# A change to a kernel

A Trainium2 kernel in raw Bass. Each change is traced through the code before it is run; then its result is given, and at the end why.

## The inputs

From the reference program:

~~~python
kernel_name = 'mk_gnn_preln_d4_gnn_r32_7f8534'
~~~

The reference program's inputs, by name, type and shape:

~~~text
x: float32 [3125, 256]
src: int32 [50000]
dst: int32 [50000]
edge_weight: float32 [50000]
L0_gnn_eps: float32 [1]
L0_gnn_W1: float32 [256, 256]
L0_gnn_b1: float32 [256]
L0_gnn_g1: float32 [256]
L0_gnn_be1: float32 [256]
L0_gnn_W2: float32 [256, 256]
L0_gnn_b2: float32 [256]
L0_gnn_g2: float32 [256]
L0_gnn_be2: float32 [256]
L1_gnn_W1: float32 [256, 256]
L1_gnn_b1: float32 [256]
L1_gnn_W2: float32 [512, 256]
L1_gnn_b2: float32 [256]
L1_gnn_Wl: float32 [512, 256]
L1_gnn_bl: float32 [256]
L1_gnn_root_idx: int32 [128]
L2_gnn_W: float32 [256, 256]
L2_gnn_b: float32 [256]
L3_gnn_W1: float32 [256, 1024]
L3_gnn_att_src1: float32 [4, 256]
L3_gnn_att_dst1: float32 [4, 256]
L3_gnn_b1: float32 [1024]
L3_gnn_gn_w: float32 [1024]
L3_gnn_gn_b: float32 [1024]
L3_gnn_gn_ms: float32 [1024]
L3_gnn_W2: float32 [1024, 256]
L3_gnn_att_src2: float32 [1, 256]
L3_gnn_att_dst2: float32 [1, 256]
L3_gnn_b2: float32 [256]
~~~

## The kernel

This version passes the check below. Parts that the changes do not touch are left out, as marked.

~~~python
from contextlib import ExitStack
import concourse.bass as bass
from concourse import mybir
ALU = mybir.AluOpType
ACT = mybir.ActivationFunctionType
F32 = mybir.dt.float32
BF16 = mybir.dt.bfloat16
I32 = mybir.dt.int32
U32 = mybir.dt.uint32
U16 = mybir.dt.uint16
AX_X = mybir.AxisListType.X
N = 3125
Q = 125
NB = N // Q
D = 256
KT = D // 128
E = 50000
EC = E // Q
HEADS = 4
WIDE = HEADS * D
CT = WIDE // 128
ROWS = NB * 128
SC = 8
NSC = EC // SC
EA = 4
# ... lines 26 to 31 stand in the diff
TRASH = ROWS * ROW
HALF = [(0, 13), (13, 12)]
COLS = [nj * Q for j0, nj in HALF]
CHUNKS = [[(0, 4 * Q), (4 * Q, 4 * Q), (8 * Q, 4 * Q), (12 * Q, Q)], [(0, 4 * Q), (4 * Q, 4 * Q), (8 * Q, 4 * Q)]]
MGROUPS = [[(0, 4), (4, 4), (8, 4), (12, 1)], [(0, 4), (4, 4), (8, 4)]]
# ... lines 37 to 40 left out
PB = NB // PARTS
PW = PB * Q
# ... lines 43 to 45 left out
    slot, width, count, prior = [], [], [], []
# ... lines 47 to 75 left out
class Chain:
# ... lines 77 to 80 left out
    def mark(self, ins):
        self.n += 1
        ins.then_inc(self.sem, 1)
    def join(self, but=0):
# ... lines 85 to 96 left out
def gnn_stack(nc, x, src, dst, edge_weight, eps0, W01, b01, g01, be01, W02, b02, g02, be02,
              W11, b11, W12, b12, Wl1, bl1, root_idx, W2, b2, W31, as31, ad31, b31, gnw, gnb, gnms,
              W32, as32, ad32, b32, out):
    with ExitStack() as ctx:
        sems = {}
        def S(name):
            if name not in sems:
                sems[name] = ctx.enter_context(nc.semaphore(name))
            return sems[name]
        def sb(name, shape, dt=F32):
# ... lines 107 to 117 left out
        X = sb("X", [128, NB, D])
        H = sb("H", [128, NB, D])
        B = sb("B", [128, NB * D])
        Fb = sb("Fb", [128, KT * N])
        R = sb("R", [128, 4 * N])
        PT = sb("PT", [128, 4 * 4 * Q])
# ... lines 124 to 126 left out
        Xf, Hf = [t[:, :, :].rearrange("p j f -> p (j f)") for t in (X, H)]
# ... lines 128 to 132 left out
        WSTF = [R[:, 16 * PW:20 * PW], B[:, 2816:2816 + 4 * PW]]
        CSTF = [PT[:, 0:2 * PW], B[:, 0:2 * PW]]
# ... lines 135 to 154 left out
        w01, w02, w11 = [wA[:, k * KT * D:(k + 1) * KT * D].rearrange("p (k n) -> p k n", k=KT) for k in range(3)]
# ... lines 156 to 170 left out
        ident = sb("ident", [128, 128])
        ones = sb("ones", [128, 128])
        small = sb("small", [128, 40])
# ... lines 174 to 187 left out
        iota = ag[:, :, :].rearrange("p a f -> p (a f)")[:, 0:4 * Q]
# ... lines 189 to 199 left out
        idx_i = sb("idx_i", [128, 1], I32)
        trash = sb("trash", [128, 2, SC])
        trash_i = sb("trash_i", [128, 2 * SC], I32)
        span = sb("span", [128, 4])
        S0 = 2816 + 4 * PW
        spans = B[:, S0:S0 + 4 * ECC]
# ... lines 206 to 211 stand in the diff
        wgt_c = Fb[0:ECC, 2 * CW:3 * CW]
# ... lines 213 to 219 stand in the diff
        vals = Fb[0:Q, 7 * CW + 3 * EC:7 * CW + 5 * EC].bitcast(BF16).rearrange("p (c t) -> p c t", t=4)
        key_u = w31[:, 0, 0:EC].bitcast(U32)
        val = w31[:, 1, 0:2 * EC].rearrange("p (c t) -> p c t", t=2)
        bmax = sb("bmax", [128, 1])
        bmin = sb("bmin", [128, 1])
        bminf = PT[:, 900:900 + NMG]
        tnum = PT[:, 1000:1000 + NMG]
        rsel = PT[:, 0:len(PG) * NMG].rearrange("p (g t) -> p g t", g=len(PG))
        rneedf = sb("rneedf", [128, len(PG)])
# ... lines 229 to 235 stand in the diff
        TRI = R[0:Q, M0:M0 + CW]
        TW = [R[0:Q, M0 + CW + i * (W // 2):M0 + CW + (i + 1) * (W // 2)].bitcast(BF16) for i in range(SC)]
        att1 = [B[:, 0:WIDE], B[:, WIDE:2 * WIDE]]
        att2 = [B[:, 2 * WIDE:2 * WIDE + D], B[:, 2 * WIDE + D:2 * WIDE + 2 * D]]
        att_junk = B[:, 2 * WIDE + 2 * D:2 * WIDE + 3 * D]
        ps = ctx.enter_context(nc.psum_tensor("ps", [128, 8, 512], F32))
# ... lines 242 to 325 left out
        base, total = {}, 0
# ... lines 327 to 353 left out
        denQ = PT[:, LW:LW + 3 * Q]
        def den_span(k):
            return (0, 0) if k < DPE else (0, COLS[k % 2])
        def den_adds(q):
            k, j = divmod(q, NB)
            return sum(NB for i in range(k) if den_span(i)[1]) + (j if k < STEPS + 2 and den_span(k)[1] else 0)
# ... lines 360 to 366 stand in the diff
        LNAT = 9
        WLOADS = 25
        def lnpart(l, half):
            return l if l < 2 else 2 * l - 2 + half
        NCHH = [(HALF[h][0] * Q + o, w) for h in range(2) for o, w in CHUNKS[h]]
        colb = sb("colb", [128, 2 * KT])
        @block.sync
        def _(sp):
# ... lines 375 to 391 stand in the diff
                if i < NB:
                    sp.dma_start(flat[i], zero).then_inc(S(f"zeroed{i % ZQ}"), 16)
            def pair_load(i):
                g, part = PUNITS[i]
                j0, nb = PG[g]
                if part == 0:
                    windows = sp.value_load(rneed[0:1, g:g + 1], min_val=1, max_val=NMG)
                    sp.wait_ge(S("rounds_done"), windows)
                    sp.sem_inc(S("begun"), 1)
# ... lines 401 to 405 left out
                sp.dma_start(pair_rows_at(i)[:, 0:nb, :, :],
                             pair_rows[j0:j0 + nb, :, part * PW:(part + 1) * PW, :].rearrange("m p c t -> p m c t"))\
                    .then_inc(S(f"prow{SLOT[i]}"), 16)
            sp.wait_ge(S("merged"), NSC)
# ... lines 410 to 416 left out
            for k, a in enumerate((as32, ad32)):
                sp.dma_start(att2[k], a.rearrange("h c -> (h c)").partition_broadcast(128)).then_inc(w_in, 16)
            for k, v in enumerate((b11, b12, bl1, b2, b32)):
                sp.dma_start(bcs[:, k, :], v.partition_broadcast(128)).then_inc(w_in, 16)
# ... lines 421 to 433 left out
            for k, a in enumerate((as31, ad31)):
                sp.dma_start(att1[k], a.rearrange("h c -> (h c)").partition_broadcast(128)).then_inc(S("att_in"), 16)
            sp.wait_ge(S("tr_pe"), NTR)
            sp.wait_ge(S("deg_done"), len(PUNITS))
            for q in range(4 * NB):
                k, j = divmod(q, NB)
                c0, w = HALF[k % 2][0] * Q, COLS[k % 2]
                if q >= TS:
                    sp.wait_ge(S("l12_pe"), q - TS + 1)
                sp.dma_start(TL[q % TS][:, 0:w], wt_d[j, :, c0:c0 + w]).then_inc(S(f"t_in{q % TS}"), 16)
            for q in range(4 * NB, 6 * NB):
                k, j = divmod(q, NB)
                c0, w = HALF[k % 2][0] * Q, COLS[k % 2]
# ... lines 447 to 449 left out
                sp.dma_start(C16[n % CS][:, 0:w], ct_d[j, :, c0:c0 + w]).then_inc(S(f"c16_in{n % CS}"), 16)
# ... lines 451 to 481 left out
            for q in range(STEPS * NB):
# ... lines 483 to 493 left out
                if q in XAT:
                    x0, x1 = XAT[q]
                    for p0, p1 in PART:
                        sp.dma_start(x_d[p0:p1, x0:x1], Xf[p0:p1, x0:x1]).then_inc(S("x_out"), 16)
# ... lines 498 to 518 left out
            for c in range(WS, len(WCH)):
                sp.wait_ge(S("ring_pe"), base["z3"] + WBLK[c - WS + 1])
                wide_load(c)
            sp.wait_ge(S("hmax"), 2 * NB)
            sp.wait_ge(S("ring_pe"), base["z3"] + NB)
# ... lines 524 to 526 left out
            for q in range(STEPS * NB + LCR, (STEPS + 2) * NB):
# ... lines 528 to 532 left out
                if q - STEPS * NB in XAT:
                    x0, x1 = XAT[q - STEPS * NB]
                    for p0, p1 in PART:
                        sp.dma_start(Xf[p0:p1, x0:x1], x_d[p0:p1, x0:x1]).then_inc(S("x_back"), 16)
            out_v = out.rearrange("(j p) f -> p j f", p=Q)
            for i in range(NB):
                sp.wait_ge(S("x_final"), i + 1)
                sp.dma_start(out_v[:, i, :], X[0:Q, i, :]).then_inc(S("stored"), 16)
            sp.wait_ge(S("stored"), 16 * NB)
        @block.gpsimd
        def _(pool):
            g = nc.gpsimd
            link = Chain(pool, S("pool_chain"))
# ... lines 546 to 555 stand in the diff
                   allow_small_or_imprecise_dtypes=True).then_inc(S("pool_consts"), 1)
            g.iota(landed[0:1, :], pattern=[[32, NMG // LAND], [0, LAND]], base=0, channel_multiplier=0,
# ... lines 558 to 563 stand in the diff
                pool.wait_ge(S(f"first_two{k % LAND}"), 32 * (k // LAND + 1))
# ... lines 565 to 571 stand in the diff
                    pool.wait_ge(S("zero_ok"), blocks)
                    pool.sem_inc(S("begun"), 1)
                elif k == ZREG:
# ... lines 575 to 585 stand in the diff
                    pool.sem_inc(S("begun"), 1)
                    pool.wait_ge(S(f"last_two{(k - 1) % LAND}"), one)
                    pool.sem_inc(S("begun"), 1)
                    two = pool.value_load(rwait[0:1, 1, k - 2:k - 1], min_val=32, max_val=32 * (NMG // LAND))
                    pool.wait_ge(S(f"last_two{(k - 2) % LAND}"), two)
                    pool.sem_inc(S("begun"), 1)
                for n, i in enumerate(ORDER):
                    if n == 2 and k >= 2:
                        last_two(k - 2)
                        pool.sem_inc(S("rounds_done"), 1)
                    if n == 3 and k:
                        first_two(k - 1)
                    c = k * MG + i
                    pool.indirect_dma_start(pairs, bass.IndirectOffsetOnAxis(ap=key_u[:, c:c + 1], axis=0),
                                            val[:, c, :], None, compute_op=ALU.add)\
                        .then_inc(S(f"{'first' if n < 2 else 'last'}_two{k % LAND}"), 16)
            for k in range(NMG - 2, NMG):
                first_two(k)
                last_two(k)
                pool.sem_inc(S("rounds_done"), 1)
# ... lines 606 to 629 left out
            def den_back(p, a):
                w = COLS[p % 2]
                pool.wait_ge(S(f"den_sum{a}"), 16 * sum_count((p + 1) * NB + a))
                if a == 0:
                    pool.wait_ge(S("aux_full"), aux0[p - 1] + first_of(p - 1) + 1 if p else sum(PRE))
                    pool.dma_start(PT[:, 8 * Q:w], den_d[0][p % 2]).then_inc(S("den_back"), 16)
                    return
                pool.wait_ge(S("den_back"), 32 * p + 16)
                pool.dma_start(PT[:, 8 * Q:w], den_d[1][p % 2], accum_op=ALU.add).then_inc(S("den_back"), 16)
            pool.wait_ge(S("aux_pe"), NAUX)
            g.memset(R[96:128, 0:TR * LW], 0.0).then_inc(S("rows_clear"), 1)
# ... lines 641 to 654 left out
        def _(pe):
            mm = nc.tensor.matmul
            def ring_wait(name, n):
                if n >= 4 or (n == 0 and base[name]):
                    pe.wait_ge(S("ring_ev"), base[name] + max(n - 3, 0))
# ... lines 660 to 664 left out
            def feature_product(name, w, inp, ready=None):
                n = 0
                for m, (n0, nn) in enumerate(NCH):
                    if ready:
                        pe.wait_ge(S(ready), KT * (m + 1))
                    for c in range(KT):
                        ring_wait(name, n)
                        for k in range(KT):
                            last = mm(ps[:, n % 4, 0:nn], w[:, k, c * 128:(c + 1) * 128], inp[:, k, n0:n0 + nn],
# ... lines 674 to 676 left out
            def to_nodes(name, feat, ready):
                for n, (j, nj) in enumerate(JP):
                    pe.wait_ge(S(ready), KT * ((j + nj - 1) // 4 + 1))
                    ring_wait(name, n)
                    for m in range(nj):
                        for k in range(KT):
                            last = tr(ps[0:Q, n % 4, m * D + k * 128:m * D + (k + 1) * 128],
                                      feat[:, k, (j + m) * Q:(j + m + 1) * Q], ident[:, :])
# ... lines 685 to 706 stand in the diff
                for c in range(SC):
                    k = key[:, t * SC + c:t * SC + c + 1]
                    last = tr(ps[0:Q, (t % 2) * 2 + c // 4, c % 4 * Q:(c % 4 + 1) * Q], k.to_broadcast([Q, Q]),
                              ident[0:Q, 0:Q])
                last.then_inc(S("rows_made"), 1)
            def sums(t):
                if t >= 2:
                    pe.wait_ge(S("merged"), t - 1)
# ... lines 715 to 728 stand in the diff
            pe.wait_ge(S("w01_in"), 16)
            for n, (what, g, x_) in enumerate(HW_SEQ):
                j, nj = CB[g]
                ring_wait("hw", n)
                if what == "turn":
                    features_group(n, H, x_, j, nj)
                else:
                    done = HW_SEQ.index(("turn", g, KT - 1)) + 1
                    pe.wait_ge(S("ring_ev"), base["hw"] + done)
                    for m in range(hw_blocks(g, x_)):
                        o = (x_ + m - j) * Q
                        for k in range(KT):
                            last = mm(ps[0:Q, n % 4, m * D:(m + 1) * D], HT[:, g % 2, k, o:o + Q], w01[:, k, :],
                                      start=k == 0, stop=k == KT - 1)
                    last.then_inc(S("ring_pe"), 1)
            pe.wait_ge(S("ring_ev"), base["hw"] + len(HW_SEQ))
# ... lines 745 to 792 left out
            pe.wait_ge(S("ring_ev"), base["h5"])
            def aux_item(a):
# ... lines 795 to 797 left out
                if it == "norms":
# ... lines 799 to 801 left out
                    for f in range(CT):
                        last = mm(ps[:, 7, HEADS:HEADS + 1], ones[:, :], vsb[:, f:f + 1], start=f == 0, stop=f == CT - 1,
                                  skip_group_check=True)
# ... lines 805 to 919 left out
            for n, (k, j, nj) in enumerate(QG):
# ... lines 921 to 924 left out
                if k == KT - 1 and n >= 2 * KT:
                    pe.wait_ge(S("ring_ev"), base["h5"] + n + 1 - 2 * KT)
                    score_columns(*CBL[n // KT - 2])
            pe.wait_ge(S("ring_ev"), base["h5"] + len(QG))
# ... lines 929 to 1049 left out
            def wide_block(n, slot, b, t0, t1):
                for t in range(t0, t1):
                    last = mm(ps[0:Q, n % 4, 0:D + 2], slot[:, t, b * Q:(b + 1) * Q], w32[:, t, :], start=t == 0, stop=False)
                if t1 == CT:
                    mm(ps[0:Q, n % 4, 0:D], ones[0:1, 0:Q], bcs[0:1, 4, :], start=False, stop=True).then_inc(S("ring_pe"), 1)
# ... lines 1055 to 1068 left out
            pe.wait_ge(S("ring_ev"), base["z3"] + NB)
# ... lines 1070 to 1091 left out
                else:
                    out_result(STEPS, q % NB - 2)
            for i in range(results(STEPS + 1)):
                out_result(STEPS + 1, i, True)
# ... lines 1096 to 1104 stand in the diff
                j0, nj = LNP[p][1:]
                a(lns[0:Q, 4, j0:j0 + nj], lns[0:Q, 3, j0:j0 + nj], ACT.Sqrt).then_inc(S("ln_std"), 1)
                act.wait_ge(S("ln_aff"), p + 1)
                for j in range(j0, j0 + nj):
# ... lines 1109 to 1117 stand in the diff
                if what == "turn":
                    a(HT[:, g % 2, x_, 0:nj * Q], ps[:, n % 4, 0:nj * Q], ACT.Copy).then_inc(S("ring_ev"), 1)
                else:
                    nb = hw_blocks(g, x_)
                    a(H[0:Q, x_:x_ + nb, :].rearrange("p j f -> p (j f)"), ps[0:Q, n % 4, 0:nb * D], ACT.Copy)\
# ... lines 1123 to 1134 left out
            for i, (g, part) in enumerate(PUNITS):
# ... lines 1136 to 1139 left out
                for b in range(PB):
# ... lines 1141 to 1143 left out
                    a(cst[0:Q, b, 0:nb * Q], ps[0:Q, 5 + 2 * (n % 2), 0:nb * Q], ACT.Copy).then_inc(S("tr_ev"), 1)
# ... lines 1145 to 1156 left out
            def batch_norm(y, bn, buf, bias):
                n = 0
                for n0, nn in NCH:
                    for c in range(KT):
                        act.wait_ge(S("ring_pe"), base[y] + n + 1)
# ... lines 1162 to 1171 left out
            def evac_f0(k):
# ... lines 1173 to 1175 left out
                for c, (o, w) in enumerate(CHUNKS[k % 2]):
                    if c < 3:
# ... lines 1178 to 1180 left out
                        else:
                            a(dst, src_, ACT.Copy).then_inc(S("evA"), 1)
# ... lines 1183 to 1193 left out
            for q in range(4 * NB, 6 * NB):
# ... lines 1195 to 1201 left out
                a(TL[q % TS][0:Q, 0:w], C16[n % CS][0:Q, 0:w], ACT.Copy).then_inc(S("cast"), 1)
# ... lines 1203 to 1220 left out
            def evac_step(k, dst):
# ... lines 1222 to 1228 left out
                for f in range(KT):
                    for c, (o, w) in enumerate(CHUNKS[k % 2][0:3]):
                        a(dst[:, f, o:o + w], ps[:, bank_of(f, c)[0], 0:w], ACT.Copy).then_inc(S("agg_ev"), 1)
# ... lines 1232 to 1234 left out
                if k < DPE:
                    nb, first, at = DQ[k % 2]
                    a(denQ[:, 0:nb * Q], ps[:, 6, at:at + nb * Q], ACT.Copy).then_inc(S("den_out"), 1)
# ... lines 1238 to 1255 left out
            def wide_evac(n):
                act.wait_ge(S("ring_pe"), base["z3"] + n + 1)
# ... lines 1258 to 1260 left out
                a(ald[0:Q, n, 0:2], ps[0:Q, n % 4, D:D + 2], ACT.Copy).then_inc(S("ring_ev"), 1)
# ... lines 1262 to 1272 left out
            evac_step(STEPS + 1, aggT[1])
        @block.vector
        def _(dve):
            v_ = nc.vector
# ... lines 1277 to 1288 stand in the diff
                link(ts(tmp, out_, 1.0 / Q, 0.5 / Q - 0.5, ALU.mult, ALU.add))
                link(ts(tmp, tmp, ROUND, None, ALU.add))
# ... lines 1291 to 1329 stand in the diff
                if c == 0:
                    dve.wait_ge(S("rows_made"), t + 1)
                if t:
                    dve.wait_ge(S("same_used"), SC * (t - 1) + c + 1)
# ... lines 1334 to 1351 stand in the diff
                p = lnpart(l, half)
                j0, nj = LNP[p][1:]
                L = [lns[0:Q, k, j0:j0 + nj] for k in range(6)]
                s_ = st[0:Q, j0:j0 + nj, :]
                dve.wait_ge(S("ln_st"), l * NB + j0 + nj)
                link.mark(tt(L[0], s_[:, :, 1], s_[:, :, 4], ALU.add))
                link.mark(tt(L[1], s_[:, :, 1], s_[:, :, 4], ALU.subtract))
                link(tt(L[2], s_[:, :, 2], s_[:, :, 5], ALU.add))
                link.mark(ts(L[0], L[0], 0.5, None, ALU.mult))
                link.mark(tt(L[1], L[1], L[1], ALU.mult))
                link(ts(L[2], L[2], 1.0 / D, LN_EPS, ALU.mult, ALU.add))
                stt(L[3], L[1], 0.25, L[2], ALU.mult, ALU.add).then_inc(S("ln_var"), 1)
                dve.wait_ge(S("ln_std"), p + 1)
                link(v_.reciprocal(L[4], L[4]))
# ... lines 1366 to 1378 stand in the diff
                    link(tt(low, lo0, lo1, ALU.min))
                    link.mark(tt(near[:, 1:NMG], hi3[:, 0:n1], low[:, 1:NMG], ALU.is_ge))
                    link.mark(tt(ends[:, 1:NMG], hi[:, 0:n1], lo1[:, 1:NMG], ALU.is_ge))
# ... lines 1382 to 1405 stand in the diff
                    ts(pick[:, :], node[:, :], small[:, 4:5], None, ALU.is_equal).then_inc(S("pick_made"), 1)
                    for c, (n0, nn) in enumerate(NCHH):
                        link.mark(ts(idxn[:, c:c + 1], small[:, 4:5], float(n0), None, ALU.subtract))
                    link.join()
                    ts(epsI[0:Q, :], ident[0:Q, 0:Q], small[0:Q, 5:6], None, ALU.mult).then_inc(S("eps_made"), 1)
            merged(NSC - 1)
            dve.wait_ge(S("merged"), NSC)
            def sum_stats(part, c, k):
                o, w = LCHUNKS[c]
                link.mark(v_.bn_stats(bst1[:, k, 2 * part + c, :], F[:, k, part * PW + o:part * PW + o + w]))
            seen = 0
            for i, (g, part) in enumerate(PUNITS):
# ... lines 1418 to 1420 left out
                for m in range(nb):
                    b = j0 + m - part * PB
                    if 0 <= b < PB:
                        dg = rows[0:Q, m, b * Q:(b + 1) * Q, 1]
                        tt(dg, dg, ident[0:Q, 0:Q], ALU.add).then_inc(S("diag"), 1)
                        seen += 1
                for c, (o, w) in enumerate(LCHUNKS):
                    for k in range(KT):
# ... lines 1429 to 1434 left out
                        else:
                            cp(z, ps[:, n % 4, 0:w]).then_inc(S("l0_ev"), 1)
# ... lines 1437 to 1441 left out
                    if c == 0:
                        if seen:
                            dve.wait_ge(S("diag"), seen)
                        v_.tensor_reduce(out=degp[0:Q, part, j0:j0 + nb], in_=rows[0:Q, 0:nb, :, 1],
                                         axis=AX_X, op=ALU.add).then_inc(S("deg_done"), 1)
# ... lines 1447 to 1452 left out
            def bn_stats(y, bn, buf, g_, be):
                n = 0
                for m, (n0, nn) in enumerate(NCH):
                    for c in range(KT):
                        dve.wait_ge(S("ring_ev"), base[y] + n + 1)
# ... lines 1458 to 1463 left out
                ts(aff[:, 0, 0:KT], mv[:, 0:KT, 1], BN_EPS, None, ALU.add).then_inc(S(bn + "_var"), 1)
# ... lines 1465 to 1471 left out
            ts(aff[:, 0, 0:KT], mv[:, 0:KT, 1], BN_EPS, None, ALU.add).then_inc(S("bn1_var"), 1)
# ... lines 1473 to 1478 left out
            ts(norm[0:Q, :], norm[0:Q, :], 1.0, 1.0, ALU.subtract, ALU.max).then_inc(S("deg_max"), 1)
# ... lines 1480 to 1482 left out
            cp(w2T[:, :, :].rearrange("p k n -> p (k n)"), ps[:, 7, :]).then_inc(S("aux_dve"), 1)
            for n, (j, nj) in enumerate(JP):
                dve.wait_ge(S("ring_pe"), base["l0"] + n + 1)
                xx = X[0:Q, j:j + nj, :].rearrange("p j f -> p (j f)")
                tt(xx, xx, ps[0:Q, n % 4, 0:nj * D], ALU.add).then_inc(S("ring_ev"), 1)
                dve.wait_ge(S("ring_ev"), base["l0"] + n + 1)
# ... lines 1489 to 1494 left out
            def root_row(src_, leaky):
# ... lines 1496 to 1503 left out
                dve.sem_inc(S("rootb"), 1)
            def aux_in(a):
                it, k = AUX[a]
                dve.wait_ge(S("aux_pe"), a + 1)
                if it == "norms":
                    cp(kb[:, 0, :], ps[:, 7, 0:HEADS + 1]).then_inc(S("aux_dve"), 1)
                elif it[0] == "turn":
# ... lines 1511 to 1514 left out
                    else:
                        cp(FE[:, it[2], 0:nj * Q], ps[:, 7, 0:nj * Q]).then_inc(S("aux_dve"), 1)
                elif it == "root1":
                    root_row(ps[:, 7, 0:KT], True)
                    dve.sem_inc(S("aux_dve"), 1)
                elif it == "rootr1":
                    cp(rootr[0:Q, :], ps[0:Q, 7, 0:D]).then_inc(S("aux_dve"), 1)
# ... lines 1522 to 1525 left out
                elif it[0] == "mid":
# ... lines 1527 to 1532 left out
                    ts(f, ps[:, 7, 0:w], colb[:, 2 + co:3 + co], None, ALU.add).then_inc(S("aux_dve"), 1)
# ... lines 1534 to 1537 left out
                    stt(f, f, 0.01, f, ALU.mult, ALU.max).then_inc(S("f2_done"), 1)
                elif it[0] == "bn":
                    b0, nb = it[1], it[2]
                    j0 = HALF[k % 2][0] + b0
                    tt(Bn[0:Q, j0:j0 + nb, :], ps[0:Q, 7, 0:nb * D].rearrange("p (j f) -> p j f", f=D),
                       rb.to_broadcast([Q, nb, D]), ALU.add).then_inc(S("aux_dve"), 1)
                    dve.wait_ge(S("aux_dve"), a + 1)
                    dve.sem_inc(S("bn_ready"), nb)
# ... lines 1546 to 1558 left out
                else:
# ... lines 1560 to 1566 left out
                    dve.sem_inc(S("aux_dve"), 1)
                    for m in range(nb):
                        stats_of(j0 + m)
            def evac_f1(k):
# ... lines 1571 to 1573 left out
                for c, (o, w) in enumerate(CHUNKS[k % 2][0:3]):
                    dst, src_ = aggL[:, 1, o:o + w], ps[:, bank_of(1, c)[0], 0:w]
                    if k // 2 == 1:
                        ts(dst, src_, colb[:, 1:2], None, ALU.add).then_inc(S("evD"), 1)
                    else:
                        cp(dst, src_).then_inc(S("evD"), 1)
                if k // 2 != 1:
                    return
                for c, (o, w) in enumerate(CHUNKS[k % 2][0:3]):
                    t = aggL[:, 1, o:o + w]
                    dve.wait_ge(S("evD"), EVD[k] + c + 1)
                    stt(t, t, 0.01, t, ALU.mult, ALU.max).then_inc(S("f3D"), 1)
                for c, (o, w) in enumerate(CHUNKS[k % 2]):
                    t = aggL[:, 0, o:o + w] if c < 3 else aggL[:, :, o:o + w]
                    dve.wait_ge(S("evA"), EVA[k] + c + 1)
                    stt(t, t, 0.01, t, ALU.mult, ALU.max).then_inc(S("f3A"), 1)
# ... lines 1590 to 1705 left out
            def max_out(a, half, g, adc, hd, bank):
# ... lines 1707 to 1709 left out
                v_.tensor_reduce(out=mcol[0:Q, 0, b0:b0 + nb], in_=ps[0:Q, bank, 0:nb * Q].rearrange("p (b q) -> p b q", q=Q),
                                 axis=AX_X, op=ALU.max).then_inc(S("aux_free"), 1)
# ... lines 1712 to 1944 left out
~~~

## The check

Each version is built for the chip and then run in the instruction-level simulator with its race detector on. The run must end, and the outputs must be finite and agree with the reference within bounds. A version can fail by a data race, a semaphore race, a deadlock, NaN or inf, wrong values, a read of memory that it has not written, or a refusal by the build. The simulator fills memory that was never written with NaN and refuses most reads of bytes that still belong to an earlier tile.

## Change 1, to the kernel above

~~~diff
--- before.py
+++ after.py
@@ -26,6 +26,8 @@
 ECC = EC // EA
 ZQ = 4
 ZR = 10
+ZAHEAD = 2
+STAT0 = 6
 MG = 4
 NMG = EC // MG
 ROW = 3200
@@ -206,6 +208,7 @@
         touch = B[:, S0 + 4 * ECC:S0 + 8 * ECC].rearrange("p (k t) -> p k t", k=4)
         landed = PT[:, 800:800 + NMG]
         rwait = B[:, S0 + 8 * ECC:S0 + 10 * ECC].rearrange("p (k t) -> p k t", k=2).bitcast(I32)
+        rfirst = B[:, S0 + 10 * ECC:S0 + 10 * ECC + 8].bitcast(I32)
         CW = EA * Q
         src_i = Fb[0:ECC, 0:CW].bitcast(I32)
         dst_i = Fb[0:ECC, CW:2 * CW].bitcast(I32)
@@ -213,7 +216,8 @@
         key_c = Fb[0:ECC, 3 * CW:4 * CW]
         e1 = Fb[0:ECC, 4 * CW:5 * CW]
         e2 = Fb[0:ECC, 5 * CW:6 * CW]
-        eblk = Fb[0:ECC, 6 * CW:7 * CW]
+        erow = Fb[0:ECC, 6 * CW:7 * CW]
+        esrc = Hf[0:ECC, 0:CW]
         key = Fb[0:Q, 7 * CW:7 * CW + EC]
         wgt = Fb[0:Q, 7 * CW + EC:7 * CW + 2 * EC]
         keyd = Fb[0:Q, 7 * CW + 2 * EC:7 * CW + 3 * EC]
@@ -229,7 +233,7 @@
         rneed = sb("rneed", [128, len(PG)], I32)
         later = sb("later", [128, 2, SC])
         keyf = sb("keyf", [128, 2, SC])
-        e1f, e2f = [Fb[0:Q, k * CW:k * CW + EC] for k in (4, 5)]
+        e1f, e2f = [Hf[0:Q, k * CW:k * CW + EC] for k in (2, 3)]
         bneed = sb("bneed", [128, NMG], I32)
         M0 = 2 * N
         W = SC * Q
@@ -360,7 +364,10 @@
         EVS = [7, 6]
         ev0 = [sum(EVS[i % 2] for i in range(k)) for k in range(STEPS + 3)]
         LAND = 4
+        FIRST_ROUNDS = LAND + 1
         PART = [(0, 112), (112, Q)]
+        def sum_bank(t, c):
+            return 7 if t == 0 and c < MG else 4 + t % 2
         ZREG = 64
         ORDER = [MG - 1, 1, 2, 0]
         LNP = [(0, 0, NB), (1, 0, NB)] + [(l,) + HALF[h] for l in (2, 3) for h in range(2)]
@@ -375,17 +382,20 @@
             sp.dma_start(dst_i, dst.rearrange("(c k) -> c k", k=CW)).then_inc(S("dst_in"), 16)
             sp.dma_start(src_i, src.rearrange("(c k) -> c k", k=CW)).then_inc(S("src_in"), 16)
             sp.dma_start(wgt_c, edge_weight.rearrange("(c k) -> c k", k=CW)).then_inc(S("wgt_in"), 16)
-            for p0, p1 in PART:
-                sp.dma_start(X[p0:p1, :, :], x.rearrange("(j p) f -> p j f", p=Q)[p0:p1]).then_inc(S("x_in"), 16)
-            sp.dma_start(idx_i[:, 0:1], root_idx[0:1].partition_broadcast(128)).then_inc(S("idx_in"), 16)
-            sp.dma_start(small[:, 0:1], eps0.partition_broadcast(128)).then_inc(S("idx_in"), 16)
-            sp.dma_start(w01[:, :, :], W01.rearrange("(k p) n -> p k n", p=128)).then_inc(S("w01_in"), 16)
+            def features_in():
+                for p0, p1 in PART:
+                    sp.dma_start(X[p0:p1, :, :], x.rearrange("(j p) f -> p j f", p=Q)[p0:p1]).then_inc(S("x_in"), 16)
+                sp.dma_start(idx_i[:, 0:1], root_idx[0:1].partition_broadcast(128)).then_inc(S("idx_in"), 16)
+                sp.dma_start(small[:, 0:1], eps0.partition_broadcast(128)).then_inc(S("idx_in"), 16)
+                sp.dma_start(w01[:, :, :], W01.rearrange("(k p) n -> p k n", p=128)).then_inc(S("w01_in"), 16)
             sp.wait_ge(S("zero_made"), 1)
             flat = pairs[0:TRASH, :].rearrange("(i p r c) t -> i p r (c t)", p=128, r=ZR, c=ROW // ZR)
             zero = R[:, 0:2 * ROW // ZR].unsqueeze(1).to_broadcast([128, ZR, 2 * ROW // ZR])
             sp.dma_start(pairs[TRASH:TRASH + 2 * SC * 128, :].rearrange("(p c) t -> p (c t)", p=128),
                          R[:, 0:4 * SC]).then_inc(S("zero_tail"), 16)
             for i in range(NB + ZQ):
+                if i == ZAHEAD:
+                    features_in()
                 if i >= ZQ:
                     sp.wait_ge(S(f"zeroed{i % ZQ}"), 16 * (i // ZQ))
                     sp.sem_inc(S("zero_ok"), 1)
@@ -546,10 +556,19 @@
             link(g.memset(ident[:, :], 0.0))
             g.affine_select(out=ident[:, :], in_=ident[:, :], compare_op=ALU.not_equal, fill=1.0, base=0,
                             pattern=[[-1, 128]], channel_multiplier=1).then_inc(S("ident_made"), 1)
+            link(g.iota(trash_i[:, :], pattern=[[128, 2 * SC]], base=TRASH, channel_multiplier=1))
+            both = trash[:, :, :].rearrange("p a i -> p (a i)")
+            g.tensor_copy(both, trash_i[:, :]).then_inc(S("trash_made"), 1)
             link(g.memset(TRI, 1.0))
             g.affine_select(out=TRI, in_=TRI, compare_op=ALU.is_ge, fill=0.0, base=0, pattern=[[1, CW]],
                             channel_multiplier=-1).then_inc(S("pool_consts"), 1)
-            g.iota(trash_i[:, :], pattern=[[128, 2 * SC]], base=TRASH, channel_multiplier=1).then_inc(S("pool_consts"), 1)
+            g.memset(val, 0.0).then_inc(S("pool_consts"), 1)
+            pool.wait_ge(S("trash_made"), 1)
+            g.tensor_copy(key_u.rearrange("p (t i) -> p t i", i=2 * SC), both.unsqueeze(1).to_broadcast([128, NSC // 2, 2 * SC]))\
+                .then_inc(S("pool_consts"), 1)
+            g.memset(small[:, 1:2], 0.5).then_inc(S("pool_consts"), 1)
+            g.memset(vals[:, :, 3], 1.0).then_inc(S("pool_consts"), 1)
+            pool.sem_inc(S("early_ok"), 1)
             g.iota(node[:, :], pattern=[[Q, NB]], base=0, channel_multiplier=1,
                    allow_small_or_imprecise_dtypes=True).then_inc(S("pool_consts"), 1)
             g.iota(tnum[0:1, :], pattern=[[1, NMG]], base=1, channel_multiplier=0,
@@ -558,6 +577,12 @@
                    allow_small_or_imprecise_dtypes=True).then_inc(S("pool_consts"), 1)
             g.iota(iota, pattern=[[1, 4 * Q]], base=0, channel_multiplier=0,
                    allow_small_or_imprecise_dtypes=True).then_inc(S("pool_consts"), 1)
+            r1, r2 = e1f, e2f
+            pool.wait_ge(S("wgt_split"), 2)
+            link(g.tensor_tensor(r1, wgt, vals[:, :, 0], ALU.subtract))
+            link(g.tensor_copy(vals[:, :, 1], r1))
+            link(g.tensor_tensor(r2, r1, vals[:, :, 1], ALU.subtract))
+            g.tensor_copy(vals[:, :, 2], r2).then_inc(S("vals_made"), 1)
             pool.wait_ge(S("zero_tail"), 16)
             pool.wait_ge(S("need_made"), 1)
             def first_two(k):
@@ -565,7 +590,9 @@
             def last_two(k):
                 pool.wait_ge(S(f"last_two{k % LAND}"), 32 * (k // LAND + 1))
             for k in range(NMG):
-                if k % 2 == 0:
+                if k == 0:
+                    pool.wait_ge(S("first_merged"), 1)
+                elif k == 1 or k % 2 == 0:
                     pool.wait_ge(S("merged"), k // 2 + 1)
                 if k < ZREG:
                     blocks = pool.value_load(bneed[0:1, k:k + 1], min_val=1, max_val=NB)
@@ -575,11 +602,12 @@
                     pool.wait_ge(S("zero_ok"), NB)
                 if k >= 2:
                     first_two(k - 2)
-                if k == LAND + 2:
-                    pool.wait_ge(S("rwait_made"), 2)
-                if 1 <= k < LAND + 2:
-                    first_two(k - 1)
-                    last_two(k - 1)
+                if k == 1:
+                    pool.wait_ge(S("rwait_made"), 3)
+                if 1 <= k <= FIRST_ROUNDS:
+                    landed_first = pool.value_load(rfirst[0:1, k - 1:k], min_val=1, max_val=2 * FIRST_ROUNDS + 1)
+                    pool.wait_ge(S("early_ok"), landed_first)
+                    pool.sem_inc(S("begun"), 1)
                 elif k:
                     one = pool.value_load(rwait[0:1, 0, k - 1:k], min_val=32, max_val=32 * (NMG // LAND))
                     pool.wait_ge(S(f"first_two{(k - 1) % LAND}"), one)
@@ -685,22 +713,18 @@
                     last.then_inc(S("ring_pe"), 1)
             pe.wait_ge(S("ident_made"), 1)
             tr = nc.tensor.transpose
-            pe.wait_ge(S("need_raw"), 1)
-            tr(ps[0:1, 7, 0:ECC], bmax[0:ECC, 0:1], ident[0:ECC, 0:ECC])
-            tr(ps[0:1, 7, ECC:2 * ECC], bmin[0:ECC, 0:1], ident[0:ECC, 0:ECC]).then_inc(S("needT"), 1)
-            pe.wait_ge(S("span_made"), 1)
-            for i in range(4):
-                last = tr(ps[0:1, 6, i * ECC:(i + 1) * ECC], span[0:ECC, i:i + 1], ident[0:ECC, 0:ECC])
-            last.then_inc(S("spanT"), 1)
-            pe.wait_ge(S("key_made"), 1)
             pe.wait_ge(S("wgt_in"), 16)
             for a in range(EA):
-                tr(ps[0:Q, 4, a * ECC:(a + 1) * ECC], key_c[:, a * Q:(a + 1) * Q], ident[0:ECC, 0:ECC])
+                last = tr(ps[0:Q, 5, a * ECC:(a + 1) * ECC], wgt_c[:, a * Q:(a + 1) * Q], ident[0:ECC, 0:ECC])
+            last.then_inc(S("edge_pe"), 1)
+            pe.wait_ge(S("edge_dve"), 1)
             for a in range(EA):
-                last = tr(ps[0:Q, 5, a * ECC:(a + 1) * ECC], wgt_c[:, a * Q:(a + 1) * Q], ident[0:ECC, 0:ECC])
-            last.then_inc(S("edgeT"), 1)
-            pe.wait_ge(S("edges_laid"), 2)
-            pe.wait_ge(S("vals_made"), 1)
+                last = tr(ps[0:Q, 4, a * ECC:(a + 1) * ECC], key_c[:, a * Q:(a + 1) * Q], ident[0:ECC, 0:ECC])
+            last.then_inc(S("edge_pe"), 1)
+            pe.wait_ge(S("edge_dve"), 2)
+            tr(ps[0:1, 7, 0:ECC], bmax[0:ECC, 0:1], ident[0:ECC, 0:ECC])
+            tr(ps[0:1, 7, ECC:2 * ECC], bmin[0:ECC, 0:1], ident[0:ECC, 0:ECC]).then_inc(S("edge_pe"), 1)
+            pe.wait_ge(S("edge_dve"), 3)
             def key_rows(t):
                 if t >= 2:
                     pe.wait_ge(S("same_made"), SC * (t - 1))
@@ -715,14 +739,22 @@
                 for c0 in range(SC):
                     pe.wait_ge(S("same_made"), SC * t + c0 + 1)
                     for c in range(c0, c0 // MG * MG + MG):
-                        last = mm(ps[0:Q, 4 + t % 2, c * 4:(c + 1) * 4], TW[c0][:, c * Q:(c + 1) * Q],
-                                  vals[:, t * SC + c0, :], start=c0 == 0 and c == 0, stop=c0 == c, skip_group_check=True)
+                        last = mm(ps[0:Q, sum_bank(t, c), c * 4:(c + 1) * 4], TW[c0][:, c * Q:(c + 1) * Q],
+                                  vals[:, t * SC + c0, :], start=c0 == c and (c == 0 or t == 0 and c == MG), stop=c0 == c,
+                                  skip_group_check=True)
                     last.then_inc(S("same_used"), 1)
             key_rows(0)
+            pe.wait_ge(S("edge_dve"), 4)
+            for i in range(4):
+                last = tr(ps[0:1, 6, i * ECC:(i + 1) * ECC], span[0:ECC, i:i + 1], ident[0:ECC, 0:ECC])
+            last.then_inc(S("edge_pe"), 1)
+            pe.wait_ge(S("vals_made"), 1)
             for t in range(NSC):
-                if t + 1 < NSC:
-                    key_rows(t + 1)
+                if t:
+                    key_rows(t + 1) if t + 1 < NSC else None
                 sums(t)
+                if t == 0:
+                    key_rows(1)
             pe.wait_ge(S("merged"), NSC)
             pe.wait_ge(S("ln_done"), 1 * NB)
             pe.wait_ge(S("eps_made"), 1)
@@ -1096,9 +1128,19 @@
         @block.scalar
         def _(act):
             a = nc.scalar.activation
-            act.wait_ge(S("edgeT"), 1)
-            a(wgt.rearrange("p (c i) -> p i c", i=EA), ps[0:Q, 5, 0:EC].rearrange("p (i c) -> p i c", i=EA), ACT.Copy)\
-                .then_inc(S("edges_laid"), 1)
+            act.wait_ge(S("edge_pe"), 1)
+            wgt_rows = ps[0:Q, 5, 0:EC].rearrange("p (i c) -> p i c", i=EA)
+            a(vals[:, :, 0].rearrange("p (c i) -> p i c", i=EA), wgt_rows, ACT.Copy).then_inc(S("wgt_split"), 1)
+            a(wgt.rearrange("p (c i) -> p i c", i=EA), wgt_rows, ACT.Copy).then_inc(S("wgt_split"), 1)
+            act.wait_ge(S("zero_made"), 1)
+            nothing = R[96:128, 0:1]
+            for t in WSTF + CSTF[1:] + [PT[:, :]]:
+                a(t[96:128, :], nothing.to_broadcast([32, t.shape[1]]), ACT.Copy).then_inc(S("stage_clear"), 1)
+            for r in range(FIRST_ROUNDS):
+                act.wait_ge(S(f"first_two{r % LAND}"), 32 * (r // LAND + 1))
+                act.sem_inc(S("early_ok"), 1)
+                act.wait_ge(S(f"last_two{r % LAND}"), 32 * (r // LAND + 1))
+                act.sem_inc(S("early_ok"), 1)
             def normalise(l, half, dst):
                 p = lnpart(l, half)
                 act.wait_ge(S("ln_var"), p + 1)
@@ -1109,9 +1151,9 @@
                     a(dst[0:Q, j, :], X[0:Q, j, :], ACT.Relu,
                       scale=lns[0:Q, 4, j:j + 1], bias=lns[0:Q, 5, j:j + 1]).then_inc(S("ln_done"), 1)
             normalise(0, 0, H)
-            act.wait_ge(S("stage_clear"), 1)
+            act.wait_ge(S("stage_clear"), 4)
             act.wait_ge(S("rneed_made"), 1)
-            act.wait_ge(S("rwait_made"), 2)
+            act.wait_ge(S("rwait_made"), 3)
             for n, (what, g, x_) in enumerate(HW_SEQ):
                 j, nj = CB[g]
                 act.wait_ge(S("ring_pe"), base["hw"] + n + 1)
@@ -1277,12 +1319,7 @@
             tt, ts, stt, cp = v_.tensor_tensor, v_.tensor_scalar, v_.scalar_tensor_tensor, v_.tensor_copy
             link = Chain(dve, S("dve_chain"))
             v_.memset(R[:, 0:2 * ROW // ZR], 0.0).then_inc(S("zero_made"), 1)
-            link.mark(v_.memset(val, 0.0))
-            link.mark(v_.memset(keyd, 0.0))
-            link.mark(v_.memset(small[:, 1:2], 0.5))
-            for t in WSTF + CSTF[1:]:
-                link.mark(v_.memset(t[96:128, :], 0.0))
-            v_.memset(PT[96:128, :], 0.0).then_inc(S("stage_clear"), 1)
+            link.mark(v_.memset(later[:, :, :], 0.0))
             v_.memset(ones[:, :], 1.0).then_inc(S("ones_made"), 1)
             def block_of(out_, in_i, tmp):
                 link(cp(out_, in_i))
@@ -1291,39 +1328,29 @@
                 link(ts(tmp, tmp, ROUND, None, ALU.subtract))
             dve.wait_ge(S("dst_in"), 16)
             block_of(e1, dst_i, e2)
+            link.mark(stt(erow, e2, 128.0 - Q, e1, ALU.mult, ALU.add))
+            dve.wait_ge(S("src_in"), 16)
+            link(cp(esrc, src_i))
+            stt(key_c, erow, float(ROW), esrc, ALU.mult, ALU.add).then_inc(S("edge_dve"), 1)
             link.mark(v_.tensor_reduce(out=bmin[0:ECC, 0:1], in_=e2, axis=AX_X, op=ALU.min))
-            v_.tensor_reduce(out=bmax[0:ECC, 0:1], in_=e2, axis=AX_X, op=ALU.max).then_inc(S("need_raw"), 1)
+            v_.tensor_reduce(out=bmax[0:ECC, 0:1], in_=e2, axis=AX_X, op=ALU.max).then_inc(S("edge_dve"), 1)
+            dve.wait_ge(S("edge_pe"), 2)
+            cp(key.rearrange("p (c i) -> p i c", i=EA), ps[0:Q, 4, 0:EC].rearrange("p (i c) -> p i c", i=EA))\
+                .then_inc(S("edge_dve"), 1)
             link.mark(v_.tensor_reduce(out=span[0:ECC, 0:1], in_=e1, axis=AX_X, op=ALU.max))
             link.mark(v_.tensor_reduce(out=span[0:ECC, 1:2], in_=e1[:, 0:3 * Q], axis=AX_X, op=ALU.max))
             link.mark(v_.tensor_reduce(out=span[0:ECC, 2:3], in_=e1[:, 0:Q], axis=AX_X, op=ALU.min))
             link(v_.tensor_reduce(out=span[0:ECC, 3:4], in_=e1[:, Q:CW], axis=AX_X, op=ALU.min))
-            dve.sem_inc(S("span_made"), 1)
-            link(stt(e1, e2, 128.0 - Q, e1, ALU.mult, ALU.add))
-            dve.wait_ge(S("src_in"), 16)
-            link(cp(e2, src_i))
-            stt(key_c, e1, float(ROW), e2, ALU.mult, ALU.add).then_inc(S("key_made"), 1)
-            dve.wait_ge(S("needT"), 1)
+            dve.sem_inc(S("edge_dve"), 1)
+            dve.wait_ge(S("trash_made"), 1)
+            dve.wait_ge(S("edge_dve"), 3)
+            both = trash[:, :, :].rearrange("p a i -> p (a i)")
+            link.mark(tt(keyd.rearrange("p (t i) -> p t i", i=2 * SC), key.rearrange("p (t i) -> p t i", i=2 * SC),
+                         both[0:Q, :].unsqueeze(1).to_broadcast([Q, NSC // 2, 2 * SC]), ALU.subtract))
+            dve.wait_ge(S("edge_pe"), 3)
             ts(bneed[0:1, :], ps[0:1, 7, 0:ECC], 1.0, None, ALU.add).then_inc(S("need_made"), 1)
+            dve.wait_ge(S("pool_consts"), 9)
             link.mark(cp(bminf[0:1, :], ps[0:1, 7, ECC:2 * ECC]))
-            dve.wait_ge(S("spanT"), 1)
-            link(cp(spans[0:1, :], ps[0:1, 6, 0:4 * ECC]))
-            dve.wait_ge(S("edgeT"), 1)
-            cp(key.rearrange("p (c i) -> p i c", i=EA), ps[0:Q, 4, 0:EC].rearrange("p (i c) -> p i c", i=EA))\
-                .then_inc(S("edges_laid"), 1)
-            dve.wait_ge(S("edges_laid"), 2)
-            dve.wait_ge(S("pool_consts"), 6)
-            both = trash[:, :, :].rearrange("p a i -> p (a i)")
-            link(cp(both, trash_i[:, :]))
-            link(cp(key_u.rearrange("p (t i) -> p t i", i=2 * SC), both.unsqueeze(1).to_broadcast([128, NSC // 2, 2 * SC])))
-            link(tt(keyd.rearrange("p (t i) -> p t i", i=2 * SC), key.rearrange("p (t i) -> p t i", i=2 * SC),
-                    both[0:Q, :].unsqueeze(1).to_broadcast([Q, NSC // 2, 2 * SC]), ALU.subtract))
-            r1, r2 = e1f, e2f
-            link.mark(v_.memset(vals[:, :, 3], 1.0))
-            link(cp(vals[:, :, 0], wgt))
-            link(tt(r1, wgt, vals[:, :, 0], ALU.subtract))
-            link(cp(vals[:, :, 1], r1))
-            link(tt(r2, r1, vals[:, :, 1], ALU.subtract))
-            cp(vals[:, :, 2], r2).then_inc(S("vals_made"), 1)
             dve.wait_ge(S("ones_made"), 1)
             def same(t, c):
                 k = key[:, t * SC + c:t * SC + c + 1]
@@ -1334,18 +1361,19 @@
                 lo, b = c % MG * Q, c // MG
                 stt(TW[c][:, b * CW + lo:(b + 1) * CW], ps[0:Q, (t % 2) * 2 + b, lo:CW], k, TRI[:, 0:CW - lo],
                     ALU.is_equal, ALU.mult, accum_out=later[0:Q, t % 2, c:c + 1]).then_inc(S("same_made"), 1)
-            def merged(t):
-                dve.wait_ge(S("same_used"), SC * (t + 1))
-                dve.wait_ge(S("same_made"), SC * (t + 1))
+            def merged(t, c0=0, c1=SC, name="merged"):
+                dve.wait_ge(S("same_used"), SC * t + c1)
+                dve.wait_ge(S("same_made"), SC * t + c1)
                 link.join()
-                cc = slice(t * SC, (t + 1) * SC)
-                sums = ps[0:Q, 4 + t % 2, 0:4 * SC].rearrange("p (c t) -> p c t", t=4)
-                n_ = later[0:Q, t % 2, :]
+                cc = slice(t * SC + c0, t * SC + c1)
+                sums = ps[0:Q, sum_bank(t, c0), 4 * c0:4 * c1].rearrange("p (c t) -> p c t", t=4)
+                n_ = later[0:Q, t % 2, c0:c1]
+                kf = keyf[0:Q, t % 2, c0:c1]
                 link.mark(v_.tensor_reduce(out=val[0:Q, cc, 0], in_=sums[:, :, 0:3], axis=AX_X, op=ALU.add))
                 link.mark(cp(val[0:Q, cc, 1], sums[:, :, 3]))
                 link.join()
-                link(stt(keyf[0:Q, t % 2, :], n_, 1.0, keyd[:, cc], ALU.is_equal, ALU.mult))
-                tt(key_u[0:Q, cc], keyf[0:Q, t % 2, :], trash[0:Q, t % 2, :], ALU.add).then_inc(S("merged"), 1)
+                link(stt(kf, n_, 1.0, keyd[:, cc], ALU.is_equal, ALU.mult))
+                tt(key_u[0:Q, cc], kf, trash[0:Q, t % 2, c0:c1], ALU.add).then_inc(S(name), 1)
             def stats_of(j):
                 v_.bn_stats(st[0:Q, j, :], X[0:Q, j, :]).then_inc(S("ln_st"), 1)
             def ln_scale(l, half, fold=False):
@@ -1366,13 +1394,18 @@
                 if fold:
                     link(tt(L[4], L[4], norm[0:Q, j0:j0 + nj], ALU.mult))
                 stt(L[5], L[0], -1.0, L[4], ALU.mult, ALU.mult).then_inc(S("ln_aff"), 1)
-            link(v_.memset(later[:, :, :], 0.0))
             for t in range(NSC):
                 for c in range(SC):
                     same(t, c)
-                    if c == SC // 2 and t:
+                    if t == 0 and c == MG + 1:
+                        merged(0, 0, MG, "first_merged")
+                    if t == 1 and c == 0:
+                        merged(0, MG, SC)
+                    if c == SC // 2 and t > 1:
                         merged(t - 1)
-                if t == 1:
+                if t == 0:
+                    dve.wait_ge(S("edge_pe"), 4)
+                    link(cp(spans[0:1, :], ps[0:1, 6, 0:4 * ECC]))
                     hi, hi3, lo0, lo1 = [spans[0:1, i * ECC:(i + 1) * ECC] for i in range(4)]
                     low, near, ends, far = [touch[0:1, i, :] for i in range(4)]
                     n1, n2 = NMG - 1, NMG - 2
@@ -1382,24 +1415,27 @@
                     link(tt(far[:, 2:NMG], hi[:, 0:n2], low[:, 2:NMG], ALU.is_ge))
                     link(tt(near[:, 1:NMG], near[:, 1:NMG], ends[:, 1:NMG], ALU.max))
                     link(tt(near[:, 2:NMG], near[:, 2:NMG], far[:, 2:NMG], ALU.max))
+                    f_ = FIRST_ROUNDS
+                    link(stt(low[:, 0:f_], near[:, 1:f_ + 1], 2.0, tnum[0:1, 0:f_], ALU.mult, ALU.mult))
+                    ts(rfirst[0:1, 0:f_], low[:, 0:f_], 1.0, None, ALU.add).then_inc(S("rwait_made"), 1)
                     stt(rwait[0:1, 0, 0:n1], near[:, 1:NMG], 32.0, landed[0:1, 0:n1], ALU.mult, ALU.add)\
                         .then_inc(S("rwait_made"), 1)
                     stt(rwait[0:1, 1, 0:n2], near[:, 2:NMG], 32.0, landed[0:1, 0:n2], ALU.mult, ALU.add)\
                         .then_inc(S("rwait_made"), 1)
-                if t == 2:
-                    dve.wait_ge(S("stage_clear"), 1)
+                if t == 4:
+                    dve.wait_ge(S("stage_clear"), 4)
                     for g in range(len(PG)):
                         link.mark(stt(rsel[0:1, g, :], bminf[0:1, :], PG[g][0] + PG[g][1] - 0.5, tnum[0:1, :], ALU.is_lt, ALU.mult))
                     link.join()
                     link(v_.tensor_reduce(out=rneedf[0:1, :], in_=rsel[0:1, :, :], axis=AX_X, op=ALU.max))
                     ts(rneed[0:1, :], rneedf[0:1, :], 1.0, None, ALU.max).then_inc(S("rneed_made"), 1)
-                if t == 3:
+                if t == STAT0:
                     dve.wait_ge(S("x_in"), 32)
-                if 3 <= t < 3 + NB:
-                    stats_of(t - 3)
-                if t == 3 + NB:
+                if STAT0 <= t < STAT0 + NB:
+                    stats_of(t - STAT0)
+                if t == STAT0 + NB:
                     ln_scale(0, 0)
-                if t == 5 + NB:
+                if t == STAT0 + 2 + NB:
                     dve.wait_ge(S("idx_in"), 32)
                     link(cp(small[:, 4:5], idx_i[:, 0:1]))
                     link.mark(ts(small[:, 5:6], small[:, 0:1], 1.0, None, ALU.add))
~~~

### Trace

1. Hunks in order.
- Constants `ZAHEAD`, `STAT0`; `rfirst` (8 words of B after `rwait`).
- `eblk` becomes `erow`; `esrc` moves to `Hf[0:ECC, 0:CW]`, `e1f`/`e2f` to Hf.
- `FIRST_ROUNDS = 5`; `sum_bank` puts t=0, c<4 in bank 7.
- Sync: `features_in` moves into the zeroing loop at i=2.
- Pool: trash, `val`, `key_u`, `small`, `vals[...,3]` and the vals split move here; `trash_made`, `early_ok`, `pool_consts` to 9.
- Pool rounds: round 0 on `first_merged`, rounds 1 to 5 on `early_ok`.
- PE: transposes reordered on `edge_pe`/`edge_dve`; `sums` uses `sum_bank`.
- ACT: `vals[:, :, 0]` and `wgt`, four staging clears (R, B, B, PT), the landing counter.
- DVE: memsets removed, edge setup reordered, `merged` split for t=0, `rfirst` built, statistics start at t=6.

2. Sizes. EC = 400, ECC = 100, NMG = 100, NSC = 50, CW = 500. `rfirst` ends at S0 + 1008 = 3824 + 4·PW, within B's 6400 if PW ≤ 644. `PARTS` is left out. `WSTF[0] = R[:, 16 * PW:20 * PW]` in R of 4·3125 = 12500 columns gives PW ≤ 625; `LCHUNKS` has two chunks per part, `bst1` indexed `2 * part + c`, as for a part wider than one 512-column bank. With PW = PB·125 and 25 blocks, PW = 625 (PARTS = 5) is the fitting value. Then `rfirst` ends at 6324 and fits.

3. Edge handshake. PE: wgt (`edge_pe` 1), then `edge_dve` 1 (key_c), key (2), then `edge_dve` 2 (bmax), need (3), then `edge_dve` 3 (key laid), `key_rows(0)`, then `edge_dve` 4 (spans), transposes (4). DVE waits `edge_pe` 2, 3, 4 at matching places, the last only after t=0. There, `merged(0, 0, MG, ...)` needs `same_used` 4, from `sums(0)`, which follows the span transposes; these need only `edge_dve` 4, issued earlier. No cycle.

4. `pool_consts`: TRI 1, val 2, key_u 3, small 4, vals 5, node 6, tnum 7, landed 8, iota 9. DVE waits for 9 before `same`. The Pool vals chain links each dependent step and waits `wgt_split` 2, so both ACT outputs exist. All operands are SBUF, legal for Pool. `trash` is written before `trash_made`, awaited by Pool and DVE.

5. PSUM for t=0. c0=0 starts bank 7 with c=0 and feeds c=0..3; c0=4 reaches c=4..7 and starts bank 4 once with c=4. Bits of one group are not cleared by the other, since the banks differ, which is the rule the Trainium skill's page on PSUM gives for `first_mm`. DVE's reads of bank 7 for `bneed` and `bminf` precede `same_made` 1, which PE awaits. `first_merged` reads bank 7 after `same_used` 4, while PE goes on in bank 4. At t=1 the sums use bank 5, whose ACT reads lie before `vals_made`. At t=49, bank 5 follows `merged` 48. No collision.

6. `early_ok`: Pool adds 1, then ACT adds two per landed round. Round k waits `near[k]·2·k + 1`: k=1 gives 1 or 3, k=5 gives 1 or 11. ACT's increments follow Pool's own through round 0's DMAs. For r=4 ACT waits 64 on `first_two0`; round 4 is issued after rounds 0 to 2 passed their waits, so 32 cannot be a mixture of rounds 0 and 4.

7. Could ACT's waits stall DVE? Rounds 0 to 4 need `merged` 3, reached in t=3. DVE's `stage_clear` 4 wait at t=4 needs clears issued before ACT's landing loop. `ln_scale` at t=31 needs ACT after round 4, which is independent of it. It ends.

8. H scratch: `esrc`, `e1f`, `e2f` are finished before round 0 can be issued; ACT writes H only after five rounds landed. Uses of Hf in the left-out setup are not visible.

9. Staging clears. The removed DVE lines were `v_.memset(t[96:128, :], 0.0)` over WSTF, CSTF[1:] and PT; they stood ahead of `same` on the same engine. They are now ACT copies:
`a(t[96:128, :], nothing.to_broadcast(...), ACT.Copy).then_inc(S("stage_clear"), 1)`.
Which live buffers do they touch? The first is R[96:128, 10000:12500]. `TW` starts at M0 + CW = 6250 + 500 = 6750, each `W // 2` = 500 wide. TW[6] is 9750..10250 and TW[7] is 10250..10750, partitions 0 to 124. So partitions 96 to 124, columns 10000 to 10750, are written by both ACT and DVE.

10. What orders the two? ACT clears after `edge_pe` 1, `zero_made` and its two wgt copies. DVE's `same(0, 6)` writes TW[6] after `rows_made` 1, `pool_consts` 9 and, through `merged(0, 0, MG, ...)`, `same_used` 4. That chain goes PE `sums(0)`, `vals_made`, Pool, `wgt_split` 2. `wgt_split` 2 comes from the activation before the first clear, so it says nothing about the clear. `rows_made` comes from PE after `edge_dve` 3, with no ACT involved. The only `stage_clear` wait on DVE is `if t == 4:`, after TW[6] and TW[7] have been written four times and more. PE's reads of those bytes in `sums(0)` to `sums(4)` wait on `same_made`, also without the clear. In the opposite direction ACT waits for nothing of `same`. Nothing orders the write-write pair, nor the clear against PE's read.

11. Does the timing hide it? The clear is about 2500 elements at 0.833 ns, roughly 2.3 µs, beginning right after `wgt_split` 2, while Pool still has four steps and PE and DVE more. On the likely schedule the clear lands before TW[6], so the values may come out right. That is an outcome of timing, not a semaphore, and a detector judging by order reports it.

12. The other clears: WSTF[1] is B[96:128, 2816:5316], ending at S0, and CSTF[1] is B[96:128, 0:1250]; the spans and `rwait` start at S0. PT's `bminf`, `landed`, `tnum` and `rsel` are used on partition 0 only. These do not overlap. The source `R[96:128, 0:1]` is zero after `zero_made`.

13. Weighing: the handshakes, banks and `early_ok` close. The open place is ACT's first clear against DVE's TW[6] and TW[7] on partitions 96 to 124, resting on PW = 625, inferred since `PARTS` is unprinted. The forecast is a data race reported in SBUF buffer R, ahead of any possible wrong value from a late clear.

Verdict before the run: it fails with a data race (chance of passing: 17 in 100).

### Result

The version failed with a data race.

~~~text
RaceCondition: Single-core race (core 0)
WRITE(R) without proper synchronization with prior op WRITE(R) which is Activation instruction #3, but this WRITE is only synchronized with Activation instructions through #2.
Prior Instruction I-16960 : ACT Activation wait:S[zero_made]>=1 out=[dt.float32@R_set+1210000:[[12500, 32], [1, 2500]]] in=[dt.float32@R_set+1200000:[[12500, 32], [0, 2500]], 0, 1, 0] func=ActivationFunctionType.Copy  update:S[stage_clear]++1
Current Instruction I-19027 : DVE TensorScalarPtr out=[dt.bfloat16@R_set+20250:[[25000, 125], [1, 250]], dt.float32@later_set+6:[[16, 125], [1, 1]]] in=[dt.float32@ps_set+762:[[4096, 125], [1, 250]], dt.float32@Fb_set+3506:[[6250, 125], [1, 1]], dt.float32@R_set+6250:[[12500, 125], [1, 250]]] op0=AluOpType.is_equal reverse0=False op1=AluOpType.mult reverse1=False apply_transpose=False is_tensor_scalar_addr=False is_scalar_tensor_tensor=True is_tensor_tensor_scan=False negate_second_output=False  update:S[same_made]++1
~~~

## Trying a fix

Steps 9 and 10 found this. The ACT write at `R_set+1210000`, 2500 columns, is the first staging clear; the DVE write at bf16 offset 20250, column 10125, is `same(0, 6)` into `TW[6]`. "Through #2" is `wgt_split` 2. DVE needs `stage_clear` 1 before `TW[6]`.

~~~diff
--- before.py
+++ after.py
@@ -1400,4 +1400,5 @@
                     if t == 0 and c == MG + 1:
                         merged(0, 0, MG, "first_merged")
+                        dve.wait_ge(S("stage_clear"), 1)
                     if t == 1 and c == 0:
                         merged(0, MG, SC)
~~~

The wait stands after `same(0, 5)` and before `same(0, 6)`, so every DVE write of `TW[6]` and `TW[7]` follows the clear, and PE's reads follow through `same_made`. The clears need only `edge_pe` 1 and `zero_made`, both given earlier, so no cycle forms. The later three increments come from the same ACT queue. The other clears overlap no printed early buffer. What remains is a second race that the first one hid, likely only in left-out lines. Chance of passing: 82 in 100.

The patched version passed the check.

The run confirms that one wait suffices in the simulator; the patched version was not run on a chip. The patch cures the fault, since the awaited count is raised by the clear. The second race that the forecast guessed in left-out lines did not show. DVE gives up overlap of the clear with `same(0, 6)` onward. The wait could also stand beside `ones_made`, but would then hold `same(0, 0)` too.

## Why change 1 failed

The Trainium skill's architecture page gives the rule: engines run in parallel and synchronise only through semaphores, so a count raised by an earlier instruction does not cover a later one. Before the change the clears were DVE memsets ahead of `same` in DVE's own queue. On a chip a late clear could zero mask entries and change sums.

The trace in hindsight. Steps 9 and 10 decided it, naming the same pair and the same limit at `wgt_split` 2.

Step 9 is false in extent: "columns 10000 to 10750, are written by both". `same` writes only bf16 750 to 1000 of `TW[6]` (float columns 10125 to 10250) and bf16 875 to 1000 of `TW[7]` (10687.5 to 10750).

Step 6 is false in "after rounds 0 to 2 passed their waits": `last_two(2)` comes at `n == 2` of round 4, after its first two DMAs. The `first_two0` conclusion stands, since round 0 is awaited earlier.

Step 12 is false in "the spans and `rwait` start at S0": only the spans do, and `rwait` starts at S0 + 8·ECC = 6116. Its conclusion stands, since the clear of `WSTF[1]` ends at 5316.

Step 2 inferred PW = 625 without `PARTS`; the message's offset and width confirm it. Step 8 rested partly on left-out Hf uses, and the patched version passed with that layout.

To carry over. When a write moves to another engine, compute the overlap of its bytes with every other view of that buffer, and find for each overlapping access a chain of waits that orders the two, for example a wait on a count that the write itself raises. A count raised by an earlier instruction on that engine does not cover the write.
